# A change to a kernel

A Trainium2 kernel in raw Bass for eight cores. Each change is traced through the code before it is run; then its result is given, and at the end why.

## The inputs

From the reference program:

~~~python
kernel_name = 'mk_recurrent_d2_jaxref_r8_0ba7a1'
~~~

The reference program's inputs, by name, type and shape, before any split over the cores:

~~~text
L0_attn_x: float32 [4, 256, 512]
L0_attn_wq: float32 [512, 512]
L0_attn_wk: float32 [512, 512]
L0_attn_wv: float32 [512, 512]
L0_attn_wo: float32 [512, 512]
L0_ffn_gate_w: float32 [8, 512]
L0_ffn_gate_b: float32 [8]
L0_ffn_expert_w: float32 [8, 512, 512]
L0_ffn_expert_b: float32 [8, 512]
L1_attn_w_qkv: float32 [768, 512]
L1_attn_b_qkv: float32 [768]
L1_attn_w_dense: float32 [512, 512]
L1_attn_b_dense: float32 [512]
L1_ffn_router_w: float32 [4, 512]
L1_ffn_A: float32 [4, 16, 512]
L1_ffn_B: float32 [4, 512, 16]
~~~

## The kernel

This version passes the check below. Parts that the changes do not touch are left out, as marked.

~~~python
from collections import namedtuple
from contextlib import ExitStack
import numpy as np
import concourse.bass as bass
from concourse import mybir
from concourse.alu_op_type import AluOpType as ALU
F32 = mybir.dt.float32
F16 = mybir.dt.float16
BF16 = mybir.dt.bfloat16
U32 = mybir.dt.uint32
ACT = mybir.ActivationFunctionType
AX = mybir.AxisListType
CORES = 8
BATCH, SEQ, C = 4, 256, 512
P = 128
TILES = SEQ // P
CH = C // P
QT = (TILES, 1)
HEADS, HD = 32, 16
KV_HEADS = 8
GROUP = 4
PAIRS = GROUP // 2
GROUPS = HEADS // GROUP
BLK = 64
MAXROW = 3 * HD
FLAG = MAXROW + 2
BIG = 32768.0
VW = 2 * HD + 1
EXPERTS = 8
RANK, LORA = 16, 4
# ... lines 31 to 33 left out
STEPS = 3 * CH
FIRST = 5
WHOLE = 2
XS, WS = 16.0, 128.0
OUT = 1.0 / (XS * WS)
W_QKV0, W_QKV1 = 1536, 768
LATE = W_QKV0 // 512
UNITS = EXPERTS + 1
ROUTER_AT = EXPERTS
# ... lines 43 to 51 stand in the diff
    ctx = ExitStack()
    with ctx:
        def sb(name, shape, dt=F32):
            return ctx.enter_context(nc.sbuf_tensor(name, shape, dt))
        def ps(name, shape, dt=F32):
            return ctx.enter_context(nc.psum_tensor(name, shape, dt))
        w_all = sb("w_all", [P, EXPERTS, 2, CH, 512], F16)
# ... lines 59 to 64 stand in the diff
        slots = sb("slots", [P, SLOTS, SLOT])
        const = sb("const", [P, W_CONST])
# ... lines 67 to 73 stand in the diff
        upper = sb("upper", [P, P], F16)
        mask_qk = sb("mask_qk", [P, P], BF16)
        mask_kq = sb("mask_kq", [P, P], BF16)
        minus_half = sb("minus_half", [P, TILES])
        x0 = sb("x0", [P, TILES, C])
        xn = sb("xn", [P, TILES, C])
        ffn = sb("ffn", [P, TILES, C])
        th = xn
        result = ffn[:, 0, :]
        stats = sb("stats", [P, TILES, 6])
        mv = sb("mv", [P, TILES, 2])
# ... lines 85 to 92 stand in the diff
        ks0, ks1 = sb("ks0", [P, TILES, HEADS, BLK], F16), sb("ks1", [P, TILES, KV_HEADS, 2, BLK], F16)
        ks = [ks0[:], ks1[:].rearrange("p t h r k -> p t (h r) k")]
        y_split = ks0[:].rearrange("p t h k -> p (t h k)")[:, 0:2 * TILES * C].rearrange("p (i t n) -> p i t n", i=2, t=TILES)
        vs = [sb("vs0", [P, TILES, HEADS, VW], F16), sb("vs1", [P, TILES, KV_HEADS, VW], F16)]
# ... lines 97 to 101 left out
        p32 = sb("p32", [P, 4 * 512])
        rot, cosx = p32, p32[:, W_QKV1:2 * W_QKV1]
        p_his = sb("p_his", [P, 2, 3 * 512], F16)
        p_hi = [p_his[:, i, :] for i in range(2)]
        x32T = p_his[:].rearrange("p i n -> p (i n)").bitcast(F32)[:, 0:CH * SEQ].rearrange("p (c n) -> p c n", c=CH)
        p_lo = sb("p_lo", [P, 3 * 512], F16)
# ... lines 108 to 110 left out
        recip = sb("recip", [P, TILES, GROUP])
# ... lines 112 to 116 left out
        chosen = sb("chosen", [P, TILES, EXPERTS], F16)
# ... lines 118 to 132 left out
        mid = sb("mid", [P, LORA * RANK])
# ... lines 134 to 139 left out
        psO = ps("psO", [P, 512])
        tT = psT[:, :].bitcast(F16)
        o_ps = psO[:, 0:TILES * GROUP * (HD + 1)].rearrange("p (t h v) -> p t h v", t=TILES, h=GROUP)
        both = """x_in xn bn mv var rstd xt_ps xt_hi xt_lo proj small rope v_hi v_lo qk_hi qk_again qk_lo cleared logits top top_at top_f
# ... lines 144 to 153 stand in the diff
        def block_of(e):
            return (e + LATE) % EXPERTS
        def weight(name, dst, src, at, width):
            step = SLOT // width
# ... lines 158 to 163 left out
        for part in range(3):
# ... lines 165 to 168 left out
        for e in range(EXPERTS):
            weight(f"exp{e}", w_all[:, block_of(e)], a["w_exp"][e], 0, 512)
        weight("o0", w_o0, a["w_o0"], 0, C)
        weight("kv1", w_qkv1, a["w_kv1"], 512, 256)
        weight("q1", w_qkv1, a["w_q1"], 0, 512)
# ... lines 174 to 182 stand in the diff
            return dst, slot[:, 0:dst.shape[2]]
# ... lines 184 to 190 stand in the diff
            def until(self, up_to):
                lo, self.count = self.count, max(self.count, up_to)
                return range(lo, self.count)
        def heads(x, lo, hi):
            return x[:, lo:hi].rearrange("p (h d) -> p h d", d=HD)
        def stacks(l, t, part):
            if part == 1:
                return ks0[:, t] if l == 0 else ks1[:, t]
            return qs[0][:, t] if l == 0 else qs[1][:, 0, part // 2 * HEADS // 2:(part // 2 + 1) * HEADS // 2]
        def stacked(l, part, lo, hi):
            src = heads(rot, lo, hi)
            return src.unsqueeze(2).broadcast_to([P, KV_HEADS, 2, HD]) if l == 1 and part == 1 else src
# ... lines 203 to 205 left out
        def number0(t, part):
            return TILES * part + t
        def done(l, t):
            return t + 1 if l == 0 else TILES - t
        def maxima_before(n):
# ... lines 211 to 256 stand in the diff
        K_AT = PAIRS * SEQ
        def turned_queries(l):
            w = P * QT[l]
# ... lines 260 to 262 left out
        def queries(x, pair):
            return qT[x.group % 2][:, pair, :] if x.layer == 0 else qT1[:, x.group, pair, :]
        def keys(x, pair):
# ... lines 266 to 292 left out
        def chunked(x):
            return x is not None and x.group % 2 == 1
        @block.sync
# ... lines 296 to 314 stand in the diff
            pool.affine_select(out=mask_qk[:], in_=mask_qk[:], compare_op=ALU.is_ge, fill=NEG, base=0,
                               pattern=[[-1, P]], channel_multiplier=1).then_inc(s["masks"], 1)
            pool.affine_select(out=mask_kq[:], in_=mask_kq[:], compare_op=ALU.is_ge, fill=NEG, base=0,
                               pattern=[[1, P]], channel_multiplier=-1).then_inc(s["masks"], 1)
# ... lines 319 to 326 left out
            def clear_keys():
                pool.wait_ge(s["expert"], UNITS)
                pool.memset(w_all[:, LATE].rearrange("p a c n -> p (a c n)").bitcast(F32), 0.0).then_inc(s["off_diag"], 1)
            clear(0)
            pool.iota(iota, [[int(XS), SEQ]], base=0, channel_multiplier=0, allow_small_or_imprecise_dtypes=True)
            pool.memset(upper[:], XS).then_inc(s["upper"], 1)
# ... lines 333 to 345 stand in the diff
                        m = number0(t, part)
                        lo, hi = 512 * m, 512 * (m + 1)
                    else:
                        m, lo, hi = PROJ1[t, part]
                    pool.wait_ge(s[f"qk_hi{l}"], m + 1)
                    dst, src, low = stacks(l, t, part), stacked(l, part, lo, hi), (2 if part == 1 else 1) * HD
                    pool.tensor_tensor(dst[..., low:low + HD], src, dst[..., 0:HD], ALU.subtract).then_inc(s[f"qk_lo{l}"], 1)
            def low_parts(x):
                w = low_share(x)
# ... lines 355 to 360 stand in the diff
                pool.wait_ge(s["gather"], 2)
                pool.memset(ffn[:], 0.0).then_inc(s["ffn_in"], 1)
                for x in these:
                    low_parts(x)
                clear_keys()
            def run1(these):
# ... lines 367 to 381 stand in the diff
                    act.activation(dst[:, 0], src, ACT.Copy, scale=WS).then_inc(s["w_hi"], 1)
            def job(bank, kind, *at):
                ps = bank_of[bank]
                half = ps.bitcast(F16)
                if kind in ("weights", "high"):
                    split(*at)
                elif kind == "turn":
                    l, t = at
                    act.wait_ge(s[f"xt_ps{l}"], done(l, t))
                    if l == 0:
                        act.activation(x32T[:, :, t * P:(t + 1) * P], ps.rearrange("p (c n) -> p c n", c=CH),
                                       ACT.Copy, scale=XS * WS).then_inc(s["x_32"], 1)
                    act.activation(xT[:, 0, :, t * P:(t + 1) * P], ps.rearrange("p (c n) -> p c n", c=CH),
                                   ACT.Copy, scale=XS).then_inc(s[f"xt_hi{l}"], 1)
                elif kind == "proj":
# ... lines 397 to 405 left out
                    elif l == 0:
                        act.wait_ge(s["v_ps"], t + 1)
                        act.activation(vs[0][:, t, :, 0:HD], heads(ps, 0, 512), ACT.Copy, scale=OUT).then_inc(s["v_hi0"], 1)
                    elif part == 1:
                        act.wait_ge(s["proj1"], PROJ1[t, part][0] + 1)
                        act.activation(vs[1][:, t, :, 0:HD], heads(ps, 128, 256), ACT.Copy, scale=OUT).then_inc(s["v_hi1"], 1)
                elif kind == "stack":
                    l, t, part = at
                    if l == 0:
                        m = number0(t, part)
                        lo, hi = 512 * m, 512 * (m + 1)
                    else:
                        m, lo, hi = PROJ1[t, part]
# ... lines 419 to 429 stand in the diff
                        last = act.activation(xs[0][c][:], psBW[:, c // 2, SEQ * (c % 2):SEQ * (c % 2 + 1)], ACT.Copy)
                    last.then_inc(s["xs_hi"], 1)
                elif kind == "chosen":
                    act.wait_ge(s["chosen_T"], 1)
                    act.activation(permT[:], half[:, 0:TILES * SEQ].rearrange("p (t n) -> p t n", t=TILES), ACT.Copy, scale=XS * WS).then_inc(s["permT"], 1)
                    act.activation(chosenT[:], half[0:EXPERTS, TILES * SEQ:(TILES + 1) * SEQ], ACT.Copy, scale=XS).then_inc(s["chosenT"], 1)
                elif kind == "split_y":
                    t, = at
                    act.wait_ge(s["mixed"], UNITS - 1 + t)
                    act.activation(y_split[:, 0, t, :], ffn[:, t, :], ACT.Copy, scale=OUT).then_inc(s["y_hi"], 1)
# ... lines 440 to 461 left out
            def turned(x):
                act.wait_ge(s["t1"], x.n + 1)
                act.activation(qT[x.group % 2][:], turned_queries(x.layer), ACT.Copy)
                if x.n > 1:
                    act.wait_ge(s["st"], x.n - 1)
                dst, src = kT[x.group % 2], tT[:, K_AT:K_AT + PAIRS * SEQ].rearrange("p (j n) -> p j n", j=PAIRS)
                act.activation(dst[BLK:P, :, 1, :], src[BLK:P], ACT.Copy).then_inc(s["q_t"], 1)
# ... lines 469 to 471 left out
            def softmax(x, part):
                n, w = x.n, score_banks(x.layer)
                scale = HD ** -0.5 if x.layer == 0 else 1.0 / HD
                src = scores_place(x).rearrange("p a n -> p (a n)")
                if part == 0:
                    act.wait_ge(s["st"], n + 1)
                    if n > 1:
                        act.wait_ge(s["pv"], last_in_high_place(x))
                    act.activation(high_place(x), src, ACT.Exp, scale=scale).then_inc(s["p_hi"], 1)
                else:
                    if n:
                        act.wait_ge(s["p_lo"], last_in_place(x))
                    if last_in_place(x) > SHARED[0]:
                        act.wait_ge(s["p_lo_rest"], sum(m < last_in_place(x) for m in SHARED))
                    act.activation(exact_place(x), src, ACT.Exp, scale=scale).then_inc(s["p32"], 1)
            def chunk_hi(x):
                l, c = x.layer, x.group // 2
# ... lines 489 to 501 stand in the diff
                    if k + 2 < GROUPS:
                        turned(these[k + 2])
                    if k > 2 and k % 2 == 1:
# ... lines 505 to 516 stand in the diff
                for k in range(GROUPS + 1):
                    if k:
# ... lines 519 to 525 left out
                    for x in beside1.get(k, []) if k else []:
                        job(*x)
# ... lines 528 to 534 stand in the diff
                dve.wait_ge(s["const"], 16)
                dve.wait_ge(s[name], value)
            so_far = Pieces()
            def split(up_to):
                for i in so_far.until(up_to):
                    dst, src = piece(i)
                    dve.wait_ge(s["w_hi"], halves(i + 1))
                    dve.scalar_tensor_tensor(out=dst[:, 1], in0=src, scalar=WS, in1=dst[:, 0],
                                             op0=ALU.mult, op1=ALU.subtract).then_inc(s["w_lo"], 1)
# ... lines 544 to 551 left out
            def norm_x(l, t):
                dve.wait_ge(s[f"rstd{l}"], done(l, t))
                dve.tensor_scalar(xn[:, t, :], x0[:, t, :], mv[:, t, 0:1], rstd[:, t:t + 1],
                                  ALU.subtract, ALU.mult).then_inc(s[f"xn{l}"], 1)
# ... lines 556 to 610 left out
            def gates():
# ... lines 612 to 619 left out
                dve.tensor_scalar(r_gate[:], r_exp[:], r_rec[:, 0:1], LORA_SCALE * OUT * XS,
                                  ALU.mult, ALU.mult).then_inc(s["r_gate"], 1)
                dve.wait_ge(s["r_gate"], 1)
                dve.wait_ge(s["mid_raw"], 1)
                each = mid[:].rearrange("p (e r) -> p e r", e=LORA)
                dve.tensor_tensor(each, each, r_gate[:].unsqueeze(2).broadcast_to([P, LORA, RANK]), ALU.mult).then_inc(s["mid"], 1)
                dve.wait_ge(s["mid"], 1)
                dve.tensor_copy(mid16[:, 0, :], mid[:]).then_inc(s["mid_hi"], 1)
# ... lines 628 to 633 stand in the diff
                    dve.memset(ks[l][:, 1, :, FLAG], 0.0)
                    if l == 0:
                        dve.memset(qs[l][:, 0, :, FLAG], 0.0)
                    last_ = dve.memset(qs[l][:, QT[l] - 1, :, FLAG], BIG)
                last_.then_inc(s["flags"], 1)
            def job(bank, kind, *at):
# ... lines 640 to 647 stand in the diff
                    t, = at
                    norm_var(1, t, t + 1, done(1, t))
                elif kind == "norm1":
                    norm_x(1, *at)
                elif kind == "turn":
                    l, t = at
                    tok = slice(t * P, (t + 1) * P)
                    dve.wait_ge(s[f"xt_hi{l}"], done(l, t))
                    dve.scalar_tensor_tensor(out=xT[:, 1, :, tok], in0=ps.rearrange("p (c n) -> p c n", c=CH), scalar=XS,
                                             in1=xT[:, 0, :, tok], op0=ALU.mult, op1=ALU.subtract).then_inc(s[f"xt_lo{l}"], 1)
# ... lines 658 to 665 left out
                elif kind == "gather" and at[0] == 1:
                    dve.wait_ge(s["gather"], 2)
# ... lines 668 to 672 left out
                elif kind == "choose":
                    (choose, route)[at[0]]()
                elif kind == "split_y":
                    t, = at
# ... lines 677 to 682 stand in the diff
                    l, t, part = at
                    if l == 0 and part < 2:
                        m = number0(t, part)
                        dst = rot[:, 512 * m:512 * (m + 1)]
                        dve.wait_ge(s["rot"], number0(t, part) + 1)
                        dve.scalar_tensor_tensor(out=dst, in0=ps, scalar=rope0[:, t, 0:1], in1=dst,
                                                 op0=ALU.mult, op1=ALU.add).then_inc(s["rope0"], 1)
                    if l == 1:
                        n_h, half = KV_HEADS if part == 1 else HEADS // 2, HD // 2
                        w = HD * n_h
                        m, at_lo, at_hi = PROJ1[t, part]
                        dst = heads(rot, at_lo, at_hi)
# ... lines 695 to 697 left out
                        for lo in (0, half):
                            hi = half - lo
                            last_ = dve.tensor_tensor(dst[:, :, lo:lo + half], heads(ps, 0, w)[:, :, hi:hi + half],
# ... lines 701 to 739 left out
                    dve.tensor_tensor(x0[:, t, :], x0[:, t, :], ffn[:, t, :], ALU.add).then_inc(s["resid"], 1)
# ... lines 741 to 769 left out
                dve.tensor_copy(dst[0:BLK, :, 0, :], src[0:BLK]).then_inc(s["k_t"], 1)
# ... lines 771 to 780 left out
                    dve.tensor_reduce(out, src, AX.X, ALU.max, negate=True).then_inc(s["s_max"], 1)
            def outputs(x):
# ... lines 783 to 792 left out
                dst = attn[l][:, :, at:at + GROUP * HD].rearrange("p t (h d) -> p t h d", d=HD)
                dve.tensor_tensor(dst, o_ps[:, 0:w, :, 0:HD], recip[:, 0:w].unsqueeze(3).broadcast_to([P, w, GROUP, HD]),
                                  ALU.mult).then_inc(s[f"attn{l}"], 1)
            def low_rest(x):
                lo, hi = low_share(x), 512 * score_banks(x.layer)
                dve.wait_ge(s["p32"], x.n + 1)
                dve.wait_ge(s["pv"], last_low(x))
                dve.tensor_tensor(low_place(x)[:, lo:hi], exact_place(x)[:, lo:hi], high_place(x)[:, lo:hi],
                                  ALU.subtract).then_inc(s["p_lo_rest"], 1)
            def chunk_lo(x):
                l, c = x.layer, x.group // 2
                dve.wait_ge(s[f"at_hi{l}"], c + 1)
                dve.scalar_tensor_tensor(out=aT[l][:, 1, c, :], in0=turned_chunk(l), scalar=XS, in1=aT[l][:, 0, c, :],
                                         op0=ALU.mult, op1=ALU.subtract).then_inc(s[f"at_lo{l}"], 1)
            loaded = []
# ... lines 808 to 818 stand in the diff
                loaded.append(dve.value_load(first[0:1, 0:1], min_val=1, max_val=EXPERTS))
                for k in range(GROUPS):
# ... lines 821 to 829 left out
                    split(split_by[2 * k + 2])
                    job(0, "expert", k)
                    if k:
# ... lines 833 to 843 stand in the diff
                    if k + 1 < GROUPS:
                        maxima(these[k + 1])
# ... lines 846 to 852 left out
                    if k < GROUPS:
                        for x in beside1.get(k, []):
                            job(*x)
                outputs(these[GROUPS - 1])
# ... lines 857 to 884 stand in the diff
                at = slice(t * P, (t + 1) * P)
                steps = [(c, i, j) for c in range(CH) for i, j in ((0, 0), (0, 1), (1, 0))]
                for c, i, j in steps[slice(*part)]:
                    last_ = pe.matmul(out, lhs[:, i, c, at], w[:, j, c, lo:lo + out.shape[1]], start=start and (c, i, j) == steps[0],
                                      stop=(c, i, j) == steps[-1])
                return last_
            def whole_product(out, t):
                pe.wait_ge(s["x_32"], t + 1)
                at = slice(t * P, (t + 1) * P)
                for c in range(CH):
                    if c % 2 == 0:
                        pe.wait_ge(*staged(c // 2))
                    last_ = pe.matmul(out, x32T[:, c, at], piece(c // 2)[1][:, c % 2, :], start=c == 0, stop=c == CH - 1)
                return last_
            def unit_product(out, u):
# ... lines 900 to 902 left out
                for c, i, j in steps:
                    last_ = pe.matmul(out, xs[i][c][:, at], w[:, j, c, :], start=(c, i, j) == steps[0], stop=(c, i, j) == steps[-1])
# ... lines 905 to 916 left out
            def turn_qk(x):
                g, n = x.group, x.n
                if g == 0:
                    pe.wait_ge(s["qk_lo0"], 2 * TILES)
                    pe.wait_ge(s["qk_again0"], 2 * TILES)
                    pe.wait_ge(s["cleared0"], 1)
                    pe.wait_ge(s["flags"], 1)
                if n > 1:
                    pe.wait_ge(s["qm_t"], n - 1)
                turn_q(x)
                for t in range(TILES):
                    for j in range(PAIRS):
                        at, h = K_AT + j * SEQ + t * P, GROUP * g + 2 * j
                        last = pe.transpose(tT[:, at:at + P], ks0[:, t, h:h + 2, :].rearrange("p h k -> p (h k)"), ident16[:])
                last.then_inc(s["t1"], 1)
# ... lines 932 to 1054 left out
            def job(bank, kind, *at, lo=0, hi=STEPS):
# ... lines 1056 to 1058 left out
                half = ps.bitcast(F16)
# ... lines 1060 to 1066 left out
                if kind == "turn":
                    l, t = at
                    pe.wait_ge(s[f"xn{l}"], done(l, t))
                    for c in range(CH):
                        last_ = pe.transpose(ps[:, c * P:(c + 1) * P], xn[:, t, c * P:(c + 1) * P], ident32)
                    last_.then_inc(s[f"xt_ps{l}"], 1)
                elif kind == "small":
                    l, = at
                    pe.wait_ge(s["w_lo"], halves(until["small"]))
                    pe.wait_ge(s[f"xt_lo{l}"], TILES)
                    for i in range(QT[l]):
                        width = EXPERTS if l == 0 else W_SMALL - ROUTER_AT
                        last_ = product(ps[:, width * i:width * (i + 1)], xT, i + TILES - QT[l], w_small, (0, ROUTER_AT)[l])
                    last_.then_inc(s[f"small{l}"], 1)
                elif kind == "proj":
# ... lines 1082 to 1089 stand in the diff
                            last_.then_inc(s["v_ps"] if part == 2 else s["proj0"], 1)
                    else:
                        w, row, b_at, w_at = (256, B_KV, 0, 512) if part == 1 else (256, B_Q, 128 * part, 128 * part)
                        pe.wait_ge(s["w_lo"], halves(until["kv1" if part == 1 else "q1"]))
                        pe.wait_ge(s["xt_lo1"], done(1, t))
                        add_row(ps[:, 0:w], row, b_at)
                        product(ps[:, 0:w], xT, t, w_qkv1, w_at, start=False).then_inc(s["proj1"], 1)
                elif kind == "ranks":
                    pe.wait_ge(s["chosen"], 1)
# ... lines 1099 to 1106 left out
                    for k in range(TILES):
                        last_ = pe.matmul(ps[:, EXPERTS * TILES:EXPERTS * (TILES + 1)], ones[:], below[:, k, :], start=k == 0, stop=k == TILES - 1)
# ... lines 1109 to 1165 left out
                elif kind == "queries":
# ... lines 1167 to 1170 left out
                    for j in range(HEADS // 4):
                        h = HEADS // 2 * hf + 2 * j
                        last_ = pe.transpose(half[:, j * P:(j + 1) * P], qs[1][:, 0, h:h + 2, :].rearrange("p h k -> p (h k)"), ident16[:])
                    last_.then_inc(s["queries1"], 1)
                elif kind == "keys":
# ... lines 1176 to 1178 left out
                    for h in range(KV_HEADS // 2):
                        for t in range(TILES):
                            last_ = pe.transpose(half[:, h * SEQ + t * P:h * SEQ + (t + 1) * P],
                                                 ks1[:, t, KV_HEADS // 2 * hf + h].rearrange("p r k -> p (r k)"), ident16[:])
                    last_.then_inc(s["keys1"], 1)
                elif kind == "mid":
                    pe.wait_ge(s["mid_lo"], 1)
                    pe.wait_ge(s["p32"], TILES * GROUPS - 1)
                    pe.transpose(half[:, 0:P], mid16[:].rearrange("p a n -> p (a n)"), ident16[:]).then_inc(s["mid_ps"], 1)
                elif kind == "delta":
                    pe.wait_ge(s["w_lo"], halves(N))
                    pe.wait_ge(s["s_max"], maxima_before(TILES * GROUPS))
                    pe.wait_ge(s["midT"], 1)
                    for j in range(2):
# ... lines 1193 to 1212 stand in the diff
                    if k + 1 < GROUPS:
                        pe.wait_ge(s["k_t"], k + 2)
                    turn_q(these[k]).then_inc(s["t2"], 1)
                    if k + 1 < GROUPS:
                        scores(these[k + 1], 0, 2)
                    if k + 2 < GROUPS:
                        turn_qk(these[k + 2])
                    if k > 2 and k % 2 == 1:
                        turn_chunk(these[k - 2])
# ... lines 1222 to 1227 stand in the diff
                job(7, "expert", EXPERTS)
                values(these[GROUPS - 1])
                job(out0_bank(1), "out0", 1)
                turn_chunk(these[GROUPS - 1])
                job(y_bank(1), "y", 1)
            def run1(these):
                pe.wait_ge(s["at_lo0"], CH)
# ... lines 1235 to 1259 left out
                mid, delta = beside1[GROUPS]
# ... lines 1261 to 1267 left out
            def out1_bias(bank, _):
                pe.wait_ge(s["s_max"], maxima_before(TILES * GROUPS))
# ... lines 1270 to 1276 stand in the diff
    v = {k: np.asarray(w) for k, w in inputs.items()}
    rows = np.arange(W_QKV1).reshape(KV_HEADS, GROUP + 2, HD)
    order = np.concatenate([rows[:, :GROUP].ravel(), rows[:, GROUP].ravel(), rows[:, GROUP + 1].ravel()])
# ... lines 1280 to 1289 left out
    w_qkv1 = v["L1_attn_w_qkv"][order]
# ... lines 1291 to 1304 left out
    for core in range(CORES):
        b, half = divmod(core, TILES)
        tokens = np.arange(SEQ).reshape(TILES, P)[[1 - half, half]]
        t = tokens.astype(np.float32)[:, :, None]
        freq = (t * inv).astype(np.float32)
        tables = [np.concatenate([np.cos(t) * OUT, -np.sin(t) * OUT, np.sin(t) * OUT], axis=2),
# ... lines 1311 to 1317 stand in the diff
    nc = _bacc.Bacc("TRN2", target_bir_lowering=False, num_devices=1)
    aps = {name[3:]: nc.dram_tensor(name, x.shape, mybir.dt.from_np(x.dtype), kind="ExternalInput").ap() for name, x in in_maps[0].items()}
    aps["out"] = nc.dram_tensor("out", (P, C), F32, kind="ExternalOutput").ap()
# ... lines 1321 to 1323 left out
~~~

## The check

Each version is built for the chip and then run in the instruction-level simulator with its race detector on. The run must end, and the outputs must be finite and agree with the reference within bounds. A version can fail by a data race, a semaphore race, a deadlock, NaN or inf, wrong values, a read of memory that it has not written, or a refusal by the build. The simulator fills memory that was never written with NaN and refuses most reads of bytes that still belong to an earlier tile.

## Change 1, to the kernel above

~~~diff
--- before.py
+++ after.py
@@ -43,9 +43,9 @@
 A_AT = EXPERTS + LORA
 W_SMALL = A_AT + LORA * RANK
 SLOTS = 6
+EXTRA = 5
 SLOT = 1024
-ROPE0, COS1, SIN1, IOTA, SHUT, GATE_B, IDENT = 0, 6, 38, 70, 78, 79, 87
-W_CONST = IDENT + P
+ROPE0, COS1, SIN1, IOTA, SHUT, GATE_B, W_CONST = 0, 6, 38, 70, 78, 79, 87
 B_EXP, B_O, B_Q, B_KV = 0, 32, 64, 96
 Turn = namedtuple("Turn", "layer group n")
 def build(nc, a):
@@ -59,6 +59,7 @@
         w_o0 = sb("w_o0", [P, 2, CH, C], F16)
         w_qkv1 = sb("w_qkv1", [P, 2, CH, W_QKV1], F16)
         w_o1 = sb("w_o1", [P, 2, CH, C], F16)
+        w_o1_at = nc.sbuf_base - 2 * CH * C * 2
         w_small = sb("w_small", [P, 2, CH, W_SMALL], F16)
         w_b = sb("w_b", [P, 2, 512], F16)
         bias = sb("bias", [P, 2, 512], F16)
@@ -67,7 +68,8 @@
         rope0 = const[:, ROPE0:COS1].rearrange("p (t n) -> p t n", t=TILES)
         cos1 = const[:, COS1:SIN1].rearrange("p (t n) -> p t n", t=TILES)
         sin1 = const[:, SIN1:IOTA].rearrange("p (t n) -> p t n", t=TILES)
-        iota8, shut, gate_bias, ident32 = const[:, IOTA:SHUT], const[:, SHUT:GATE_B], const[:, GATE_B:IDENT], const[:, IDENT:W_CONST]
+        iota8, shut, gate_bias = const[:, IOTA:SHUT], const[:, SHUT:GATE_B], const[:, GATE_B:W_CONST]
+        ident32 = sb("ident32", [P, P])[:]
         ident16 = sb("ident16", [P, P], F16)
         identb = sb("identb", [P, P], BF16)
         ones = sb("ones", [P, P], F16)
@@ -85,8 +87,8 @@
         var_eps = sb("var_eps", [P, TILES])
         rstd = sb("rstd", [P, TILES])
         xT = sb("xT", [P, 2, CH, SEQ], F16)
-        xT_at = nc.sbuf_base - 2 * CH * SEQ * 2
-        xs = [[nc.alloc_sbuf_tensor_at(f"xs{i}{c}", [P, SEQ], F16, offset=xT_at + 2 * SEQ * (CH * i + c)) for c in range(CH)] for i in range(2)]
+        xs_at = w_o1_at + 2 * 3 * 512
+        xs = [[nc.alloc_sbuf_tensor_at(f"xs{i}{c}", [P, SEQ], F16, offset=xs_at + 2 * SEQ * (CH * i + c)) for c in range(CH)] for i in range(2)]
         x_nat = ffn[:].rearrange("p t n -> p (t n)").bitcast(F16).rearrange("p (i t n) -> p i t n", i=2, t=TILES)
         aT = [sb(f"aT{l}", [P, 2, CH, P * QT[l]], F16) for l in range(2)]
         qs = [sb(f"qs{l}", [P, QT[l], HEADS, BLK], F16) for l in range(2)]
@@ -144,10 +146,10 @@
             attn at_ps at_hi at_lo out th gated weighed"""
         one = """const x_32 x_out w_hi w_lo ones made masks rot cosx swap flags
             mid_raw chosen chosen_T chosenT permT ranks place slot_of early first perm upper nat_hi nat_lo gather xs_hi xs_lo sel twice apart mine ffn_in expert mixed y_hi y_lo y_ps resid
-            t1 q_t k_t s_ps s_max t2 qm_t st p32 p_hi p_lo p_lo_rest pv recip
+            t1 q_t k_t s_ps s_max t2 qm_t st p32 p_hi p_lo p_lo_rest pv recip ident
             r_bias r_exp r_first r_sel r_eg r_sum r_rec r_gate mid mid_hi mid_lo mid_ps midT delta v_ps final
             queries1 keys1 q_in k_in off_diag"""
-        names = one.split() + [n + l for n in both.split() for l in "01"] + [f"staged{i}" for i in range(SLOTS)]
+        names = one.split() + [n + l for n in both.split() for l in "01"] + [f"staged{i}" for i in range(SLOTS + EXTRA)]
         s = {n: ctx.enter_context(nc.semaphore("s_" + n)) for n in names}
         block = ctx.enter_context(nc.Block())
         pieces, until = [], {}
@@ -174,9 +176,19 @@
         weight("o1", w_o1, a["w_o1"], 0, C)
         small_weight("b", w_b[:], a["w_b"])
         N = len(pieces)
+        late = [w_o0[:].rearrange("p a c n -> p (a c n)").bitcast(F32), w_qkv1[:].rearrange("p a c n -> p (a c n)").bitcast(F32)]
+        def slot_no(i):
+            return i if i < SLOTS + EXTRA else (i - SLOTS - EXTRA) % SLOTS
+        def piece_ahead(i):
+            return i - SLOTS - EXTRA if i < 2 * SLOTS + EXTRA else i - SLOTS
+        def slot_at(n):
+            if n < SLOTS:
+                return slots[:, n, :]
+            half, n = (late[0], n - SLOTS) if n < SLOTS + 2 else (late[1], n - SLOTS - 2)
+            return half[:, SLOT * n:SLOT * (n + 1)]
         def piece(i):
             dst, src = pieces[i]
-            slot = slots[:, i % SLOTS, :]
+            slot = slot_at(slot_no(i))
             if len(dst.shape) == 4:
                 c, w = dst.shape[2:]
                 return dst, slot[:, 0:c * w].rearrange("p (c w) -> p c w", c=c)
@@ -184,7 +196,8 @@
         def halves(n):
             return n - WHOLE
         def staged(i):
-            return s[f"staged{i % SLOTS}"], 16 * (i // SLOTS + 1)
+            again = 0 if i < SLOTS + EXTRA else (i - SLOTS - EXTRA) // SLOTS + 1
+            return s[f"staged{slot_no(i)}"], 16 * (again + 1)
         split_by = [until["exp0"] + k for k in range(2 * GROUPS + 2)]
         class Pieces:
             count = WHOLE
@@ -211,46 +224,42 @@
             return 3 * min(n, GROUPS) + 2 * max(n - GROUPS, 0)
         def score_banks(l):
             return 3 if l == 0 else 2
-        W = [("weights", i) for i in range(N + 1)]
-        start = [("norm0", 0), ("norm0", 1), ("turn", 0, 0), ("turn", 0, 1), ("keep_warm", 3), ("flags",), ("natural",), W[4], ("proj", 0, 0, 0), W[5], ("proj", 0, 1, 0),
-                 ("stack", 0, 0, 0), W[6], ("small", 0), ("choose", 0), ("stack", 0, 1, 0), W[7], ("proj", 0, 0, 1), ("ranks",), W[8], ("proj", 0, 1, 1),
-                 ("stack", 0, 0, 1), W[9], ("proj", 0, 0, 2), ("stack", 0, 1, 1), ("proj", 0, 1, 2)]
-        lead = [("sel",), ("gather", 0), ("gather", 1)]
-        between = [("out0_rest", 1), ("gate", 1), ("out0", 0), ("y", 0), ("out0_rest", 0), ("weigh", 1), ("resid", 1), ("var", 1), ("gate", 0), ("weigh", 0), ("norm1", 1), ("resid", 0), ("var", 0),
-                   ("turn", 1, 1), ("keep_warm", 6), ("norm1", 0), ("high", until["o1"]), W[until["o1"] - 1], ("proj", 1, 1, 0), ("turn", 1, 0), ("stack", 1, 1, 0), ("proj", 1, 1, 1), ("high", N),
-                   ("proj", 1, 0, 1), ("stack", 1, 1, 1), ("stack", 1, 0, 1), ("queries", 0),
-                   ("proj", 1, 1, 2), ("keys", 0), ("small", 1), ("stack", 1, 1, 2), ("choose", 1)]
-        beside1 = {0: [(6, "keys", 1), (0, "queries", 1)], GROUPS - 2: [(0, "gates"), (0, "weights", until["o1"])], GROUPS - 1: [(0, "weights", N)], GROUPS: [(3, "mid"), (1, "delta")]}
+        start_pe = [("turn", 0, 0), ("turn", 0, 1), ("keep_warm", 2), ("proj", 0, 0, 0), ("proj", 0, 1, 0), ("small", 0), ("proj", 0, 0, 1), ("ranks",), ("proj", 0, 1, 1),
+                    ("proj", 0, 0, 2)]
+        start_act = [("turn", 0, 0), ("turn", 0, 1), ("weights", 4), ("proj", 0, 0, 0), ("weights", 5), ("proj", 0, 1, 0), ("weights", 7), ("proj", 0, 0, 1),
+                     ("stack", 0, 0, 0), ("stack", 0, 1, 0), ("proj", 0, 1, 1), ("stack", 0, 0, 1), ("stack", 0, 1, 1), ("proj", 0, 0, 2), ("weights", 8)]
+        start_dve = [("turn", 0, 0), ("flags",), ("turn", 0, 1), ("natural",), ("weights", 4), ("proj", 0, 0, 0), ("weights", 5), ("proj", 0, 1, 0), ("small", 0), ("choose", 0),
+                     ("weights", 7), ("proj", 0, 0, 1), ("ranks",), ("again", 0, 0), ("again", 1, 0), ("proj", 0, 1, 1), ("again", 0, 1), ("again", 1, 1), ("proj", 0, 0, 2), ("weights", 8)]
+        start_pool = [("natural",), ("stack", 0, 0, 0), ("stack", 0, 1, 0), ("stack", 0, 0, 1), ("stack", 0, 1, 1)]
+        between_pe = [("out0_rest", 1), ("y", 0), ("out0", 0), ("out0_rest", 0), ("turn", 1, 1), ("keep_warm", 4), ("proj", 1, 1, 0), ("turn", 1, 0), ("proj", 1, 1, 1),
+                      ("proj", 1, 0, 1), ("queries", 0), ("proj", 1, 1, 2), ("keys", 0), ("small", 1)]
+        between_act = [("gate", 1), ("gate", 0), ("turn", 1, 1), ("high", until["o1"] - 1), ("turn", 1, 0), ("stack", 1, 1, 0), ("proj", 1, 1, 1), ("proj", 1, 0, 1),
+                       ("stack", 1, 1, 1), ("stack", 1, 0, 1), ("queries", 0), ("proj", 1, 1, 2), ("keys", 0), ("stack", 1, 1, 2), ("high", N)]
+        between_dve = [("gate", 1), ("weigh", 1), ("resid", 1), ("var", 1), ("norm1", 1), ("gate", 0), ("weigh", 0), ("turn", 1, 1), ("resid", 0), ("var", 0), ("norm1", 0),
+                       ("proj", 1, 1, 0), ("turn", 1, 0), ("proj", 1, 1, 1), ("proj", 1, 0, 1), ("proj", 1, 1, 2), ("keys", 0), ("small", 1)]
+        between_pool = [("var", 1), ("var", 0), ("stack", 1, 1, 0), ("stack", 1, 1, 1), ("stack", 1, 0, 1), ("stack", 1, 1, 2)]
+        beside1 = {0: [(6, "keys", 1), (0, "queries", 1)], 2: [(0, "choose", 1)], GROUPS - 2: [(0, "gates"), (0, "weights", until["o1"])], GROUPS - 1: [(0, "weights", N)],
+                   GROUPS: [(3, "mid"), (1, "delta")]}
         end = [(2, "out1"), (2, "add")]
         bank_of = [psW, psS[:, 0, :], psS[:, 1, :], psB[:, 0, :], psB[:, 1, :], psB[:, 2, :], psO[:], psT[:]]
-        OFF_PE = ("high", "norm0", "flags", "natural", "norm1", "weigh", "var", "gate", "gates", "add", "weights", "stack", "resid", "choose", "split_y")
+        OFF_PE = ("gates", "add", "weights", "choose", "split_y")
         def on_pe(x):
             return x[0] not in OFF_PE
         def out0_bank(t):
             return (2, 1)[t]
         def y_bank(t):
             return (4, 3)[t]
-        def banked(jobs, order):
-            out, i = [], 0
-            for x in jobs:
-                if x[0] in ("out0", "out0_rest"):
-                    out.append((out0_bank(x[1]), *x))
-                    continue
-                if x[0] in ("y", "gate"):
-                    out.append((y_bank(x[1]), *x))
-                    continue
-                if x[0] == "gather":
-                    out.append(((3, 5)[x[1]], *x))
-                    continue
-                out.append((order[i % len(order)], *x))
-                i += on_pe(x)
-            return out
-        def program(job, run0, run1):
-            for x in banked(start, (0, 1, 6, 2, 4, 3, 5, 1, 6, 0, 2)):
-                job(*x)
+        START_BANK = {("turn", 0, 0): 0, ("turn", 0, 1): 1, ("proj", 0, 0, 0): 2, ("proj", 0, 1, 0): 4, ("small", 0): 3, ("proj", 0, 0, 1): 5, ("proj", 0, 1, 1): 6,
+                      ("ranks",): 2, ("proj", 0, 0, 2): 1, ("keep_warm", 2): 6}
+        BETWEEN_BANK = {("turn", 1, 1): 5, ("keep_warm", 4): 0, ("proj", 1, 1, 0): 6, ("turn", 1, 0): 0, ("proj", 1, 1, 1): 1, ("proj", 1, 0, 1): 2, ("queries", 0): 5,
+                        ("proj", 1, 1, 2): 6, ("keys", 0): 0, ("small", 1): 5, ("out0", 0): 2, ("out0", 1): 1, ("out0_rest", 0): 2, ("out0_rest", 1): 1,
+                        ("y", 0): 4, ("y", 1): 3, ("gate", 0): 4, ("gate", 1): 3}
+        def program(job, start, run0, between, run1):
+            for x in start:
+                job(START_BANK.get(x, 0), *x)
             run0(turns(0))
-            for x in banked(between, (5, 0, 6, 0, 1, 2, 5, 6, 0, 5)):
-                job(*x)
+            for x in between:
+                job(BETWEEN_BANK.get(x, 0), *x)
             run1(turns(1))
             for x in end:
                 job(*x)
@@ -296,19 +305,28 @@
         def _(sp):
             for t in range(TILES):
                 sp.dma_start(x0[:, t, :], a["x"][:, t, :]).then_inc(s[f"x_in{t}"], 16)
-            sp.dma_start(const[:], a["const"]).then_inc(s["const"], 16)
             for i in range(N):
-                if SLOTS <= i < SLOTS + WHOLE:
-                    sp.wait_ge(s["proj0"], TILES)
-                elif i >= SLOTS:
-                    sp.wait_ge(s["w_lo"], halves(i - SLOTS + 1))
+                if i == WHOLE:
+                    sp.dma_start(const[:], a["const"]).then_inc(s["const"], 16)
+                if i >= SLOTS + EXTRA:
+                    if piece_ahead(i) < WHOLE:
+                        sp.wait_ge(s["proj0"], TILES)
+                    else:
+                        sp.wait_ge(s["w_lo"], halves(piece_ahead(i) + 1))
                 sp.dma_start(piece(i)[1], pieces[i][1]).then_inc(staged(i)[0], 16)
             sp.wait_ge(s["final"], 1)
             sp.dma_start(a["out"], result).then_inc(s["x_out"], 16)
             sp.wait_ge(s["x_out"], 16)
         @block.gpsimd
         def _(pool):
+            pool.memset(ident32, 1.0).then_inc(s["ident"], 1)
             pool.memset(minus_half[:], -0.5).then_inc(s["masks"], 1)
+            pool.wait_ge(s["ident"], 1)
+            pool.affine_select(out=ident32, in_=ident32, compare_op=ALU.is_ge, fill=0.0, base=0,
+                               pattern=[[-1, P]], channel_multiplier=1).then_inc(s["ident"], 1)
+            pool.wait_ge(s["ident"], 2)
+            pool.affine_select(out=ident32, in_=ident32, compare_op=ALU.is_ge, fill=0.0, base=0,
+                               pattern=[[1, P]], channel_multiplier=-1).then_inc(s["ident"], 1)
             pool.memset(mask_qk[:], 0.0).then_inc(s["masks"], 1)
             pool.memset(mask_kq[:], 0.0).then_inc(s["masks"], 1)
             pool.wait_ge(s["masks"], 3)
@@ -333,13 +351,15 @@
             pool.wait_ge(s["upper"], 1)
             pool.affine_select(out=upper[:], in_=upper[:], compare_op=ALU.is_gt, fill=0.0, base=0,
                                pattern=[[1, P]], channel_multiplier=-1).then_inc(s["upper"], 1)
-            def rms(l, lo, hi, count):
-                pool.wait_ge(s[f"var{l}"], count)
-                pool.tensor_tensor(rstd[:, lo:hi], var_eps[:, lo:hi], minus_half[:, lo:hi], ALU.pow).then_inc(s[f"rstd{l}"], 1)
+            def rms(l, t):
+                pool.wait_ge(s[f"var{l}"], done(l, t))
+                pool.tensor_tensor(rstd[:, t:t + 1], var_eps[:, t:t + 1], minus_half[:, t:t + 1], ALU.pow).then_inc(s[f"rstd{l}"], 1)
             def job(_, kind, *at):
                 if kind == "var":
-                    t, = at
-                    rms(1, t, t + 1, done(1, t))
+                    rms(1, *at)
+                elif kind == "natural":
+                    pool.wait_ge(s["xn0"], TILES)
+                    pool.tensor_scalar(x_nat[:, 0], xn[:], XS, None, ALU.mult).then_inc(s["nat_hi"], 1)
                 elif kind == "stack":
                     l, t, part = at
                     if l == 0:
@@ -355,6 +375,8 @@
                 pool.wait_ge(s["p32"], x.n + 1)
                 if last_low(x):
                     pool.wait_ge(s["pv"], last_low(x))
+                else:
+                    pool.wait_ge(s["chosen_T"], 1)
                 pool.tensor_tensor(low_place(x)[:, 0:w], exact_place(x)[:, 0:w], high_place(x)[:, 0:w],
                                    ALU.subtract).then_inc(s["p_lo"], 1)
             def run0(these):
@@ -367,15 +389,17 @@
                 for x in these:
                     low_parts(x)
             for t in range(TILES):
-                rms(0, t, t + 1, t + 1)
+                rms(0, t)
             clear(1)
-            program(job, run0, run1)
+            program(job, start_pool, run0, between_pool, run1)
         @block.scalar
         def _(act):
             so_far = Pieces()
             def split(up_to):
                 for i in so_far.until(up_to):
                     act.wait_ge(*staged(i))
+                    if i == until[f"exp{EXPERTS - 1}"]:
+                        act.wait_ge(s["w_lo"], halves(SLOTS + EXTRA))
                     if i == until[f"exp{EXPERTS - LATE - 1}"]:
                         act.wait_ge(s["v_ps"], TILES)
                     dst, src = piece(i)
@@ -419,11 +443,9 @@
                     dst = stacks(l, t, part)
                     act.wait_ge(s[f"rope{l}"], m + 1)
                     act.activation(dst[..., 0:HD], stacked(l, part, lo, hi), ACT.Copy).then_inc(s[f"qk_hi{l}"], 1)
-                    j = 1 if part == 1 else 2
-                    act.activation(dst[..., j * HD:(j + 1) * HD], stacked(l, part, lo, hi), ACT.Copy).then_inc(s[f"qk_again{l}"], 1)
-                elif kind == "natural":
-                    act.wait_ge(s["xn0"], TILES)
-                    act.activation(x_nat[:, 0], xn[:], ACT.Copy, scale=XS).then_inc(s["nat_hi"], 1)
+                    if l == 1:
+                        j = 1 if part == 1 else 2
+                        act.activation(dst[..., j * HD:(j + 1) * HD], stacked(l, part, lo, hi), ACT.Copy).then_inc(s["qk_again1"], 1)
                 elif kind == "gather" and at[0] == 0:
                     act.wait_ge(s["gather"], 1)
                     for c in range(CH):
@@ -489,13 +511,12 @@
                 act.wait_ge(s[f"at_ps{l}"], c + 1)
                 act.activation(aT[l][:, 0, c, :], turned_chunk(l), ACT.Copy, scale=XS).then_inc(s[f"at_hi{l}"], 1)
             def run0(these):
+                job(3, "gather", 0)
                 turned(these[0])
-                for x in banked(lead, (2,)):
-                    job(*x)
+                split(split_by[0] - 1)
+                turned(these[1])
+                job(6, "proj", 0, 1, 2)
                 split(split_by[0])
-                turned(these[1])
-                job(6, "chosen")
-                split(split_by[1])
                 for k in range(GROUPS):
                     with_maxima(these[k])
                     split(split_by[2 * k + 2])
@@ -505,12 +526,13 @@
                         chunk_hi(these[k - 2])
                     softmax(these[k], 0)
                     softmax(these[k], 1)
+                    if k == 0:
+                        job(6, "chosen")
                     split(split_by[2 * k + 3])
                 job(0, "split_y", 0)
-                split(until["kv1"])
+                split(until["q1"])
                 job(0, "split_y", 1)
                 chunk_hi(these[GROUPS - 1])
-                split(until["q1"])
             def run1(these):
                 for x in beside1[0]:
                     job(*x)
@@ -528,7 +550,7 @@
                 chunk_hi(these[GROUPS - 1])
             act.wait_ge(s["masks"], 1)
             act.activation(r_bias[:], minus_half[:, 0:1], ACT.Exp)
-            program(job, run0, run1)
+            program(job, start_act, run0, between_act, run1)
         @block.vector
         def _(dve):
             def wait_alone(name, value):
@@ -628,6 +650,7 @@
                 dve.wait_ge(s["mid_hi"], 1)
                 dve.tensor_tensor(mid16[:, 1, :], mid[:], mid16[:, 0, :], ALU.subtract).then_inc(s["mid_lo"], 1)
             def flags():
+                dve.wait_ge(s["const"], 16)
                 for l in range(2):
                     n_k = (HEADS, 2 * KV_HEADS)[l]
                     dve.tensor_copy(ks[l][:, 0, :, FLAG], shut.broadcast_to([P, n_k]))
@@ -640,8 +663,6 @@
                 ps = bank_of[bank]
                 if kind == "weights":
                     split(*at)
-                elif kind == "norm0":
-                    norm_x(0, *at)
                 elif kind == "flags":
                     flags()
                 elif kind == "var":
@@ -677,6 +698,12 @@
                     dve.wait_ge(s["y_hi"], t + 1)
                     dve.scalar_tensor_tensor(out=y_split[:, 1, t, :], in0=ffn[:, t, :], scalar=OUT, in1=y_split[:, 0, t, :],
                                              op0=ALU.mult, op1=ALU.subtract).then_inc(s["y_lo"], 1)
+                elif kind == "again":
+                    t, part = at
+                    m = number0(t, part)
+                    dst, j = stacks(0, t, part), 1 if part == 1 else 2
+                    dve.wait_ge(s["qk_hi0"], m + 1)
+                    dve.tensor_copy(dst[..., j * HD:(j + 1) * HD], dst[..., 0:HD]).then_inc(s["qk_again0"], 1)
                 elif kind == "gates":
                     gates()
                 elif kind == "proj":
@@ -808,11 +835,12 @@
             def in_second(u):
                 return (EXPERTS - loaded[0] + u) & EXPERTS
             def run0(these):
+                job(2, "sel")
+                job(5, "gather", 1)
                 k_turned(these[0])
-                for x in banked(lead, (2,)):
-                    job(*x)
                 maxima(these[0], 0, 2)
                 k_turned(these[1])
+                job(6, "proj", 0, 1, 2)
                 maxima(these[0], 2, 3)
                 split(split_by[0])
                 dve.wait_ge(s["first"], 1)
@@ -833,11 +861,12 @@
                         outputs(these[k - 1])
                 low_rest(these[GROUPS - 1])
                 job(0, "split_y", 0)
+                split(until["q1"] - 1)
                 job(7, "expert", EXPERTS)
                 job(0, "split_y", 1)
                 outputs(these[GROUPS - 1])
+                split(until["q1"])
                 chunk_lo(these[GROUPS - 1])
-                split(until["q1"] - 1)
             def run1(these):
                 maxima(these[0])
                 for k in range(GROUPS + 1):
@@ -857,28 +886,29 @@
                 for x in beside1[GROUPS]:
                     job(*x)
                 chunk_lo(these[GROUPS - 1])
+            dve.memset(ones[:], XS).then_inc(s["ones"], 1)
             for i in range(2):
                 dve.memset(kT[i][BLK:P, :, 0, :], 0.0)
                 dve.memset(kT[i][0:BLK, :, 1, :], 0.0)
             for l in range(2):
                 dve.memset(vs[l][:, :, :, HD:HD + 1], 1.0)
             dve.memset(logits[1][:, :, LORA:8], NEG)
-            dve.memset(ones[:], XS).then_inc(s["ones"], 1)
+            dve.wait_ge(s["ident"], 3)
+            dve.tensor_copy(ident16[:], ident32)
+            dve.tensor_copy(identb[:], ident32).then_inc(s["made"], 1)
             for t in range(TILES):
                 dve.wait_ge(s[f"x_in{t}"], 16)
                 norm_stats(0, t)
                 norm_var(0, t, t + 1, t + 1)
-            dve.wait_ge(s["const"], 16)
-            dve.tensor_copy(ident16[:], ident32)
-            dve.tensor_copy(identb[:], ident32).then_inc(s["made"], 1)
-            program(job, run0, run1)
+                norm_x(0, t)
+            program(job, start_dve, run0, between_dve, run1)
         @block.tensor
         def _(pe):
             def keep_warm(out, n):
                 for _ in range(n):
                     pe.matmul(out, ones[:], ones[:].unsqueeze(1).broadcast_to([P, GROUP, P]), start=True, stop=True)
             pe.wait_ge(s["ones"], 1)
-            keep_warm(psO[:], 12)
+            keep_warm(psO[:], 10)
             pe.wait_ge(s["made"], 1)
             pe.wait_ge(s["masks"], 5)
             def product(out, lhs, t, w, lo, start=True, part=(0, STEPS)):
@@ -1082,8 +1112,12 @@
                     l, t, part = at
                     if l == 0:
                         if part:
-                            pe.wait_ge(s["w_lo"], halves(until[f"qkv0_{part}"]))
-                            last_ = product(ps, xT, t, w_all[:, part], 0, part=(lo, hi))
+                            for at_lo, at_hi, late_ in ((0, STEPS // 2, 1), (STEPS // 2, STEPS, 0)):
+                                if lo <= at_lo and at_hi <= hi:
+                                    pe.wait_ge(s["w_lo"], halves(until[f"qkv0_{part}"] - late_))
+                                    if part == 1:
+                                        pe.wait_ge(s["xt_lo0"], t + 1)
+                                    last_ = product(ps, xT, t, w_all[:, part], 0, part=(at_lo, at_hi))
                         else:
                             last_ = whole_product(ps, t)
                         if hi == STEPS:
@@ -1193,20 +1227,23 @@
                         last_ = pe.matmul(ps, midT[0:(P, P // 2)[j], :], w_b[0:(P, P // 2)[j], j, :], start=j == 0, stop=j == 1)
                     last_.then_inc(s["delta"], 1)
                 elif kind == "out1":
+                    pe.wait_ge(s["w_lo"], halves(until["o1"]))
                     pe.wait_ge(s["at_lo1"], hi // 3)
                     last_ = product(ps, aT[1], 0, w_o1, 0, start=False, part=(lo, hi))
                     if hi == STEPS:
                         last_.then_inc(s["out1"], 1)
             loaded = []
             def run0(these):
-                turn_qk(these[0])
-                for x in banked(lead, (2,)):
-                    job(*x)
+                job(2, "sel")
+                job(3, "gather", 0)
+                job(5, "gather", 1)
                 pe.wait_ge(s["first"], 1)
                 loaded.append(pe.value_load(first[0:1, 0:1], min_val=1, max_val=EXPERTS))
+                turn_qk(these[0])
+                job(6, "proj", 0, 1, 2, hi=STEPS // 2)
                 scores(these[0], 0, 2)
                 turn_qk(these[1])
-                job(6, "chosen")
+                job(6, "proj", 0, 1, 2, lo=STEPS // 2)
                 scores(these[0], 2, 3)
                 for k in range(GROUPS):
                     pe.wait_ge(s["s_max"], maxima_before(k + 1))
@@ -1222,6 +1259,8 @@
                     scores_t(these[k])
                     if k + 1 < GROUPS:
                         scores(these[k + 1], 2, 3)
+                    if k == 0:
+                        job(6, "chosen")
                     job(0, "expert", k)
                     if k:
                         values(these[k - 1])
@@ -1270,7 +1309,7 @@
                 add_row(bank_of[bank], B_O)
             def job_or_rest(bank, kind, *at):
                 job(bank, kind, *at, lo=STEPS - 3 if kind == "out1" else 0)
-            program(job_or_rest, run0, run1)
+            program(job_or_rest, start_pe, run0, between_pe, run1)
 def kernel(**inputs):
     import concourse.bacc as _bacc
     from concourse.bass_utils import run_bass_kernel_spmd as _run
@@ -1311,7 +1350,7 @@
                   np.concatenate([np.cos(freq), np.cos(freq)], axis=2) * OUT,
                   np.concatenate([-np.sin(freq), np.sin(freq)], axis=2) * OUT]
         tables = [w.transpose(1, 0, 2).reshape(P, -1) for w in tables]
-        tables += [np.tile(np.arange(8), (P, 1)), np.full((P, 1), 0.0 if half else -BIG), np.tile(v["L0_ffn_gate_b"], (P, 1)), np.eye(P)]
+        tables += [np.tile(np.arange(8), (P, 1)), np.full((P, 1), 0.0 if half else -BIG), np.tile(v["L0_ffn_gate_b"], (P, 1))]
         in_maps.append({"x": v["L0_attn_x"][b][tokens].transpose(1, 0, 2),
                         "const": np.concatenate([w.astype(np.float32) for w in tables], axis=1), **shared})
     in_maps = [{"in_" + name: np.ascontiguousarray(x) for name, x in m.items()} for m in in_maps]
~~~

### Trace

1. The diff in order.
 - `EXTRA = 5`; `const` loses its identity columns, and `ident32` becomes its own tile.
 - `w_o1_at`; `xs` moves from `xT` to bytes inside `w_o1`.
 - New semaphores `ident` and `staged6..10`; `slot_no`, `piece_ahead` and `slot_at` are new, and `staged` is rewritten.
 - Per-engine job lists and fixed bank tables replace `banked`.
 - SP issues `const` after pieces 0 and 1.
 - Pool builds `ident32` and takes `natural`; `low_parts` gains a `chosen_T` wait.
 - ACT drops `natural` and the layer-0 second copy, and gains a `w_lo` wait; `chosen` moves behind `softmax(these[0], 1)`.
 - DVE gains `again`, early `norm_x`, and the `const` wait inside `flags`; its initial `const` wait goes.
 - PE splits `proj` into halves, `out1` waits on `w_lo`, and `run0` is reordered.

2. Extra slots. `w_o0` is 2·4·512·2 = 8192 B per partition, which is two slots of 4096 B. `w_qkv1` is 12288 B, which is three. Pieces 0..10 take slots 0..10. Piece 11 takes slot 0 with `piece_ahead` 0 and count 32; piece 16 takes slot 5 with ahead 5; piece 17 takes slot 0 with ahead 11 and count 48. The previous holder is right each time. Pieces 11 and 12 wait `proj0 >= 2`, after PE has read pieces 0 and 1 for both tiles.

3. Is staging in `w_o0` or `w_qkv1` overwritten too early? Their own weights follow the experts, and ACT at `i == until[f"exp{EXPERTS - 1}"]` waits `w_lo >= halves(11)` = 9, so DVE has finished pieces 2..10. DVE's low half follows ACT's `w_hi`. Closed.

4. `xs` in `w_o1`. It spans bytes 3072 to 7168 of 8192. The bump base is taken directly after `w_o1`, so the offset is right. ACT's `("high", until["o1"] - 1)` writes high channels 0 and 1, bytes 0 to 2048, clear of `xs`. `("high", N)` writes 2048 to 4096, but in `between_act` it follows `gate` and the layer-1 turns, whose inputs come after PE's last expert. DVE's low halves come in `run1`. The move keeps `xT` alive for the postponed `("proj", 0, 1, 2)`.

5. Identity. Pool's memset raises `ident` to 1; each in-place select waits 1, then 2; DVE waits 3. The conditions p−j≥0 and j−p≥0 leave the diagonal. PE waits `made`, which follows. The waits also meet the Trainium skill's warning (GPSIMD Engine Reference) that consecutive Pool instructions are no barrier between its cores.

6. `again`. ACT stacks in number order 0, 1, 2, 3; DVE waits `qk_hi0 >= m + 1` and copies the same fp16 values to column block 1 for keys, 2 for queries. Pool's low part uses the other block. Four increments meet PE's `qk_again0 >= 4`.

7. `proj` halves. STEPS is 12. The full call runs (0,6) and (6,12); `hi=6` runs only the first and `lo=6` only the second. The first six steps use channels 0 and 1, the earlier piece. `xt_lo0` is awaited in part 1, before any part 2. `v_ps` rises only at `hi == STEPS`.

8. `chosen` in bank 6. Can `values(these[0])` at k=1 overwrite it before ACT reads? PE's `turn_qk(these[3])` at k=1 waits `qm_t >= 2`. ACT's `with_maxima(these[1])`, which by its place raises `qm_t`, comes after its `chosen` job. The order holds, though the body of `with_maxima` is left out. Of the other reuse in the bank tables, ranks in bank 2 and projection (0,0,2) in bank 1 follow DVE or `xt_lo0` signals. PE's generic waits at job entry are left out.

9. Does PE's new `out1` wait deadlock? `start=False` puts `out1` behind `out1_bias`, which waits for every maximum. DVE makes the last maxima at k=6 and splits `o1` at the end of that trip. No printed line makes DVE need `out1` in between.

10. `const` and its readers. Before, DVE waited `const` before raising `made`; PE waited `made` before its first transpose; ACT's first projection came after that. ACT was ordered behind the load through this chain. Now `made` depends on `ident` only, and `const` is issued after pieces 0 and 1. DVE reads `shut` and `rope0` after the wait in `flags`, so DVE is covered.

11. Is ACT covered? DVE's layer-0 rope is `in0=ps, scalar=rope0[:, t, 0:1]` with `in1=dst`, after waiting `rot`. That supplies only cosine. The host table also holds −sin and sin, so the rotated term already in `dst` needs those columns. No printed Pool or PE job raises `rot`, which leaves ACT's `proj`. Its body is left out, so the read is inferred from this split.

12. ACT's path to `("proj", 0, 0, 0)`: `xt_ps0 >= 1`, then 2; `staged` for pieces 2 and 3; then PE's product. PE's `xt_ps0` needs `xn0`, which DVE raises before `flags`. `whole_product` needs `x_32`, raised by ACT, and `staged` of pieces 0 and 1. Apart from `staged` for pieces 2 and 3, none implies `const`. `xt_lo0 >= 2`, which would follow `flags`, is first awaited by `small` or part 1, later.

13. Can SP's issue order stand in? Pieces 2 and 3 are issued after `const`, and ACT waits for them. The Trainium skill (DMA: Bandwidth & Descriptors) says completion is not FIFO per issuing engine and only the full 16 means that all data landed. So a read of `rope0` on ACT may be unordered with the `const` load, unless an unprinted line waits.

14. Weighing. Slots, `xs`, identity, halves and `chosen` close. What stays open is the transitive `const` wait that went with the removed block, replaced for DVE alone. The old code had no need of a separate ACT wait, and the diff adds none. The forecast is a data race between the `const` DMA and ACT's first rope product, with the reservation that ACT's lines there are not printed.

Verdict before the run: it fails with a data race (chance of passing: 45 in 100).

### Result

The version passed the check. It also gave the right result on a Trainium2 chip.

## Why change 1 passed

A near version failed with a data race:

~~~text
RaceCondition: Single-core race (core 0)
READ(w_o1) without proper synchronization with prior op WRITE(w_o1) which is DVE instruction #235, but this READ is only synchronized with DVE instructions through #227.
Prior Instruction I-1113 : DVE TensorScalarPtr wait:S[s_w_hi]>=28 out=[dt.float16@w_o1_set+2048:[[4096, 128], [1, 1024]]] in=[dt.float32@slots_set:[[6144, 128], [1, 1024]], 128, dt.float16@w_o1_set:[[4096, 128], [1, 1024]]] op0=AluOpType.mult reverse0=False op1=AluOpType.subtract reverse1=False apply_transpose=False is_tensor_scalar_addr=False is_scalar_tensor_tensor=True is_tensor_tensor_scan=False negate_second_output=False  update:S[s_w_lo]++1
[cut]
~~~

From that version to this one:

~~~diff
--- before.py
+++ after.py
@@ -1228,4 +1228,5 @@
                     last_.then_inc(s["delta"], 1)
                 elif kind == "out1":
+                    pe.wait_ge(s["w_lo"], halves(until["o1"]))
                     pe.wait_ge(s["at_lo1"], hi // 3)
                     last_ = product(ps, aT[1], 0, w_o1, 0, start=False, part=(lo, hi))
~~~

The easiest place to break is PE's early reading of `w_o1`. The removed `between` list held `W[until["o1"] - 1]`, so DVE split the first `o1` piece before `run1`. `between_dve` has no such job. DVE now writes both `o1` low halves through `(0, "weights", until["o1"])` in `beside1[GROUPS - 2]`, after the maxima of that trip.

`out1` comes in parts. A part waits `at_lo1 >= hi // 3`, and `out1_bias` waits for all maxima. For an early part both can be met before that split, so neither covers it.

The added `pe.wait_ge(s["w_lo"], halves(until["o1"]))` does, and it is the only differing line of the near version. There the message names the DVE write `w_o1_set+2048`, 1024 fp16 elements: low half, channels 0 and 1. The reader is synchronized only through DVE #227, while the write is #235. The message as printed does not name the reader. The one added line is a PE wait directly before the `out1` product and it removes the fault, so the reader is on PE, at or after that place. With `w_hi>=28` and `WHOLE = 2` the piece is index 29. If `o1` is two pieces, the new wait is for 29.

The rule, from the code and message: a read on another engine needs a wait, its own or through a chain, on a count that the write itself, or a later DVE compute instruction or drain, raises.

The trace in hindsight. The forecast in step 14 went wrong. Step 10 is right that `made` no longer implies `const`, and step 12 is right that, apart from `staged` for pieces 2 and 3, the signals it lists do not imply it either. But step 11 inferred an ACT read of `rope0`, and step 14 treated its lack of a wait as likely, although neither the read nor its neighbours are printed. The pass shows that the detector found no unordered pair there. Which line orders it, no run shows. Step 13's statement that completion is not FIFO per issuing engine stands, and the simulator pass does not alter it.

Step 9 stood at the real place and asked only about deadlock. It noted that "DVE makes the last maxima at k=6 and splits `o1` at the end of that trip". That same order shows `out1_bias` cannot cover the split, so the new `w_lo` wait is needed. Step 4's "DVE's low halves come in `run1`" was also not compared with the old list, where the first came earlier.

To carry over. When a change moves a weight split later in one engine's job list, check each early reader of that weight for a wait that reaches the new position. A wait on an earlier count from the same engine does not cover it.
